# A change to a kernel

A Trainium2 kernel in raw Bass. Each change is traced through the code before it is run; then its result is given, and at the end why.

## The inputs

From the reference program:

~~~python
kernel_name = 'mk_adaln_d1_jaxref_r4_1d2b17'
_drawn_inputs = setup_inputs
def setup_inputs(seed: int=0):
    np.random.seed(seed)
    _w = jnp.asarray
    def _L0_attn_setup():
        import jax, jax.numpy as jnp
        import numpy as np
        HIDDEN = 1024
        HEAD_DIM = 128
        N_Q_HEADS = 32
        N_KV_HEADS = 8
        SLIDING_WINDOW = 256
        ROPE_THETA = 10000.0
        BATCH, SEQ = (1, 512)
        def _rope(t, pos):
            d = t.shape[-1]
            half = d // 2
            inv_freq = ROPE_THETA ** (-jnp.arange(half, dtype=jnp.float32) / half)
            ang = pos[:, None].astype(jnp.float32) * inv_freq[None, :]
            cos = jnp.cos(ang)[None, :, None, :]
            sin = jnp.sin(ang)[None, :, None, :]
            t1, t2 = (t[..., :half], t[..., half:])
            return jnp.concatenate([t1 * cos - t2 * sin, t1 * sin + t2 * cos], axis=-1)
        key = jax.random.key(seed)
        ks = jax.random.split(key, 5)
        w_scale = HIDDEN ** (-0.5)
        return {'x': jax.random.normal(ks[0], (BATCH, SEQ, HIDDEN), jnp.float32), 'wq': jax.random.normal(ks[1], (HIDDEN, N_Q_HEADS * HEAD_DIM), jnp.float32) * w_scale, 'wk': jax.random.normal(ks[2], (HIDDEN, N_KV_HEADS * HEAD_DIM), jnp.float32) * w_scale, 'wv': jax.random.normal(ks[3], (HIDDEN, N_KV_HEADS * HEAD_DIM), jnp.float32) * w_scale, 'wo': jax.random.normal(ks[4], (N_Q_HEADS * HEAD_DIM, HIDDEN), jnp.float32) * w_scale}
    _L0_attn_in = _L0_attn_setup()
    def _L0_ffn_setup():
        import jax, jax.numpy as jnp
        import numpy as np
        N_EXPERTS = 8
        TOP_K = 2
        D_MODEL = 1024
        RANK = 64
        key = jax.random.key(seed)
        k0, k1, k2, k3 = jax.random.split(key, 4)
        inputs = jax.random.normal(k0, (4, 512, D_MODEL), dtype=jnp.float32)
        gate_w = jax.random.normal(k1, (N_EXPERTS, D_MODEL), dtype=jnp.float32) * 0.02
        lora_A = jax.random.normal(k2, (N_EXPERTS, RANK, D_MODEL), dtype=jnp.float32) * 0.02
        lora_B = jax.random.normal(k3, (N_EXPERTS, D_MODEL, RANK), dtype=jnp.float32) * 0.02
        return {'inputs': inputs, 'gate_w': gate_w, 'lora_A': lora_A, 'lora_B': lora_B}
    _L0_ffn_in = _L0_ffn_setup()
    _L0_c = _w((lambda *s: np.random.randn(*s).astype(np.float32) * 0.05)(4, 1024))
    _L0_wmod = _w((lambda *s: np.random.randn(*s).astype(np.float32) * 0.05)(1024, 6 * 1024) * 1024 ** (-0.5))
    _d = {'L0_attn_x': _L0_attn_in['x'], 'L0_attn_wq': _L0_attn_in['wq'], 'L0_attn_wk': _L0_attn_in['wk'], 'L0_attn_wv': _L0_attn_in['wv'], 'L0_attn_wo': _L0_attn_in['wo'], 'L0_ffn_gate_w': _L0_ffn_in['gate_w'], 'L0_ffn_lora_A': _L0_ffn_in['lora_A'], 'L0_ffn_lora_B': _L0_ffn_in['lora_B'], 'L0_c': _L0_c, 'L0_wmod': _L0_wmod}
    _x0 = _d['L0_attn_x']
    _d['L0_attn_x'] = jax.random.normal(jax.random.fold_in(jax.random.key(seed), 1), (4, 512, 1024), dtype=_x0.dtype)
    del _x0
    return _d
def setup_inputs(seed=0):
    import zlib
    import numpy as np
    out = dict(_drawn_inputs(seed))
    spreads = {}
    factors = {'L0_ffn_gate_w': 3.524, 'L0_ffn_lora_A': 3.049, 'L0_ffn_lora_B': 3.055}
    for name, (base, spread) in spreads.items():
        noise = np.random.default_rng([zlib.crc32(name.encode()), seed]).standard_normal(out[name].shape)
        drawn = base * np.exp(spread * noise) if base else spread * noise
        out[name] = jnp.asarray(drawn.astype(out[name].dtype))
    for name, factor in factors.items():
        out[name] = (out[name] * factor).astype(out[name].dtype)
    return out
~~~

## The kernel

This version passes the check below. Parts that the changes do not touch are left out, as marked.

~~~python
from contextlib import ExitStack
import numpy as np
import concourse.bass as bass
from concourse import mybir
F32 = mybir.dt.float32
F32R = mybir.dt.float32r
U32 = mybir.dt.uint32
ALU = mybir.AluOpType
ACT = mybir.ActivationFunctionType
P = 128
BATCH, SEQ, D = 4, 512, 1024
HEADS, KV = 32, 8
GQ = HEADS // KV
HD = 128
WINDOW = 256
KT = D // P
QT = SEQ // P
UNITS = QT * GQ
SCALE = HD ** -0.5
EPS = 1e-5
E, R = 8, 64
ET = E * R // P
TILES = BATCH * QT
FAR = 3.0e38
NEG = -3.0e38
GROUPS = BATCH * KV
NC = 10
FAST_N = 256
LA = 3
LAG = 3
V_TURN = LA + 2
def key_tiles(i):
    return list(range(max(0, i - WINDOW // P), i + 1))
def constants():
    half = HD // 2
    inv = (np.float32(10000.0) ** (-np.arange(half, dtype=np.float32) / np.float32(half))).astype(np.float32)
    ang = inv[:, None] * np.arange(SEQ, dtype=np.float32)[None, :]
    cos, sin = np.cos(ang).astype(np.float32), np.sin(ang).astype(np.float32)
    p, j = np.arange(P)[:, None], np.arange(P)[None, :]
    mask = np.zeros((P, 3 * P), np.float32)
    mask[:, :P][~(j > p)] = NEG
    mask[:, 2 * P:][~(j <= p)] = NEG
    return {
        "cos": np.concatenate([cos, cos]),
        "sin": np.concatenate([-sin, sin]),
        "mask": mask,
        "ident": np.eye(P, dtype=np.float32),
        "iota": np.tile(np.arange(E, dtype=np.float32), (P, 1)),
    }
def adaln_block(nc, x, wq, wk, wv, wo, gate_wT, lora_aT, lora_bT, c, wmod, cos, sin, mask, ident, iota, out):
    x_rows = x.rearrange("b s d -> (b s) d")
    out_rows = out.rearrange("b s d -> (b s) d")
    mod_d = nc.dram_tensor("mod_scratch", (6 * BATCH, D), F32, kind="Internal").ap()
    x1_d = nc.dram_tensor("x1_scratch", (BATCH * SEQ, D), F32, kind="Internal").ap()
    with ExitStack() as top:
        def sb(stack, name, shape, dt=F32):
            return stack.enter_context(nc.sbuf_tensor(name, shape, dt))
        def sem(name):
            return top.enter_context(nc.semaphore(name))
        bank = [top.enter_context(nc.psum_tensor(f"bank{i}", [P, 512], F32)) for i in range(8)]
        ident_t = sb(top, "ident_t", [P, P])
# ... lines 62 to 68 left out
        s_id = sem("s_id")
        def plain(ins):
            return ins.wait_op(s_id, 16, "sem-ge")
        s_wm = [sem(f"s_wm{i}") for i in range(4)]
# ... lines 73 to 77 left out
        LNB = [5, 6, 3, 4, 7]
        LATE = (2, 5, 3, 4)
        LATE_BANK = [7, 5, 7, 5]
        SLICES = len(LATE) * KT
        def late_slice(eng, i):
            part, k = LATE[i // KT], i % KT
            eng.dma_start(acc[:, i % 4, :], wmod[k * P:(k + 1) * P, part * D:(part + 1) * D]).then_inc(s_wp[i % 4], 16)
        def p0_sp(eng):
            eng.dma_start(c_in[:], c.rearrange("b (k p) -> (b k) p", p=P)).then_inc(s_c0, 16)
            eng.dma_start(ident_t[:], ident).then_inc(s_id, 16)
            load_chunk(eng, 0, 5, 0)
            for k in range(KT):
# ... lines 90 to 110 left out
        def p0_act(eng):
            eng.wait_ge(s_c0, 16)
            eng.activation(c_sig[:], c_in[:], ACT.Exp, scale=-1.0).then_inc(s_sig, 1)
            first_chunk(eng, False)
            act_ln_sqrt(eng, 0)
            for j in (0, 1, 2):
                act_chunk(eng, 0, j)
            eng.wait_ge(s_mm0, KT)
            eng.activation(swapped[0][:], bank[2][:], ACT.Copy).then_inc(s_mr0, 1)
            for k in range(KT):
                act_ln_chunk(eng, 0, k, LNB[k % 5])
                if k in (3, 5):
                    act_chunk(eng, 0, 3 if k == 3 else 4)
            act_rope(eng, 0, 0)
            act_chunk(eng, 0, 5)
            for r in range(1, 1 + GQ):
                act_rope(eng, 0, r)
                if r >= 3:
                    q = r - 3
                    eng.wait_ge(s_gs, q + 1)
                    for j in range(4):
                        eng.dma_start(mod_d[LATE[q] * BATCH:(LATE[q] + 1) * BATCH, j * 256:(j + 1) * 256],
                                      mrow[q][32 * j:32 * j + BATCH, :]).then_inc(s_md[q], 16)
            for q in (2, 3):
                eng.wait_ge(s_mm1, KT * (q + 1))
                eng.wait_ge(s_md[q - 2], 64)
                eng.activation(mrow[q % 2][:], bank[LATE_BANK[q]][:, 0:256], ACT.Copy).then_inc(s_mr1, 1)
        def dve_late_gate(eng, q):
            raw = bank[LATE_BANK[q]][:, 0:256]
            eng.wait_ge(s_mm1, KT * (q + 1))
            v = 5 * q
            eng.tensor_scalar(mabs[:], raw, -1.0, None, ALU.mult).then_inc(s_gt, 1)
            eng.tensor_scalar(msgn[:], raw, 0.0, 2.0, ALU.is_ge, ALU.mult).then_inc(s_gt, 1)
            eng.wait_ge(s_gt, v + 2)
            eng.tensor_tensor(mabs[:], mabs[:], raw, ALU.max).then_inc(s_gt, 1)
            eng.tensor_scalar(msgn[:], msgn[:], -1.0, None, ALU.add).then_inc(s_gt, 1)
            eng.wait_ge(s_gt, v + 4)
            eng.tensor_scalar(mabs[:], mabs[:], 0.25, None, ALU.max).then_inc(s_gt, 1)
            eng.wait_ge(s_gt, v + 5)
            eng.tensor_tensor(mrow[q][:], msgn[:], mabs[:], ALU.mult).then_inc(s_gs, 1)
        def dve_late_columns(eng, q):
            s = LATE[q] % 3
            eng.wait_ge(s_mt1, q - 1)
            src = bank[6][:, 0:256].rearrange("p (c j q) -> p j c q", c=2, j=4)
            for j in range(4):
                dst = modT[1][:, :, s, 2 * j:2 * j + 2].rearrange("p b c -> p c b")
                eng.tensor_scalar(dst, src[:, j, :, 0:BATCH], float(s), None, ALU.add).then_inc(s_mod1, 1)
        def p0_dve(eng):
            eng.memset(cT[:], 0.0).then_inc(s_sil, 1)
            eng.wait_ge(s_sig, 1)
            eng.tensor_scalar(c_sig[:], c_sig[:], 1.0, None, ALU.add).then_inc(s_sil, 1)
            eng.wait_ge(s_sil, 2)
            eng.reciprocal(c_sig[:], c_sig[:]).then_inc(s_sil, 1)
            eng.wait_ge(s_sil, 3)
            eng.tensor_tensor(c_in[:], c_in[:], c_sig[:], ALU.mult).then_inc(s_sil, 1)
            eng.wait_ge(s_ct, 1)
            eng.tensor_copy(cT[:, :, 0:BATCH], bank[1][:, 0:KT * BATCH].rearrange("p (b k) -> p k b", b=BATCH)).then_inc(s_ctc, 1)
# ... lines 168 to 171 left out
            for s in range(2):
                for j in range(2):
                    dst = modT[0][:, :, s, 4 * j:4 * j + 4].rearrange("p b c -> p c b")
                    eng.tensor_scalar(dst, src[:, 2 * s + j, :, 0:BATCH], float(s), None, ALU.add).then_inc(s_mod0, 1)
            eng.wait_ge(s_mod0, 4)
            dve_ln_mod(eng, 0)
            for k in range(KT):
                dve_ln_chunk(eng, 0, k)
            eng.wait_ge(s_cst, 48)
            for r in range(1 + GQ):
                dve_rope(eng, 0, r)
                if r in (2, 4):
                    dve_late_gate(eng, r // 2 - 1)
            for q in (2, 3):
                dve_late_columns(eng, q)
            eng.wait_ge(s_mod1, 8)
            eng.wait_ge(s_mm1, SLICES)
            eng.memset(acc[:], 0.0).then_inc(s_acc0, 1)
        def pe_late_slices(eng, first, last):
            for i in range(first, last):
                q, k = divmod(i, KT)
                if k == 0 and q == 0:
                    eng.wait_ge(s_h, KT)
                if k == 0 and q >= 2:
                    eng.wait_ge(s_gs, q - 1)
                eng.wait_ge(s_wp[i % 4], 16 * (i // 4 + 1))
                for j in range(4):
                    m = eng.matmul(bank[LATE_BANK[q]][32 * j:32 * j + 32, 0:256], cT[:, k, :], acc[:, i % 4, j * 256:(j + 1) * 256],
                                   start=k == 0, stop=k == KT - 1)
                m.then_inc(s_mm1, 1)
        def pe_late_turn(eng, q):
            eng.wait_ge(s_mr1, q - 1)
            if q == 3:
                eng.wait_ge(s_mod1, 4)
            for cc in range(2):
                m = eng.transpose(bank[6][:, cc * P:(cc + 1) * P], mrow[q % 2][:, cc * P:(cc + 1) * P], ident_t[:])
            m.then_inc(s_mt1, 1)
        def p0_pe(eng):
            eng.wait_ge(s_id, 16)
            eng.wait_ge(s_sil, 4)
            eng.transpose(bank[1][:, 0:KT * BATCH], c_in[:], ident_t[0:KT * BATCH, 0:KT * BATCH]).then_inc(s_ct, 1)
            eng.wait_ge(s_ctc, 1)
            for k in range(KT):
# ... lines 215 to 227 left out
            for k in range(KT):
# ... lines 229 to 234 left out
                if k == KT - 1:
                    mk.then_inc(s_proj, 1)
                mq = mm3(eng, bank[1][:], sl(w_q, lambda t: t[:, k, 0:HD]), sl(hT, lambda t: t[:, k, :]), k == 0, k == KT - 1)
            mq.then_inc(s_proj, 1)
            pe_late_slices(eng, 0, 4)
            for h in range(1, GQ):
# ... lines 241 to 249 left out
        p1 = ExitStack()
        def sl(pair, f):
            return tuple(f(t) for t in pair)
        def split_pair(stack, name, shape):
            return sb(stack, name + "_hi", shape, F32R), sb(stack, name + "_lo", shape, F32R)
# ... lines 255 to 262 left out
        w_v = split_pair(p1, "w_v", [P, KT, HD])
        hT = split_pair(p1, "hT", [P, KT, SEQ])
        acc = sb(p1, "acc", [P, QT, D])
        stage = [sb(p1, f"stage{i}", [P, 1024]) for i in range(2)]
        swapped = [sb(p1, f"swapped{i}", [P, SEQ]) for i in range(2)]
# ... lines 268 to 271 left out
            cT = sb(a, "cT", [P, KT, 32])
# ... lines 273 to 275 left out
        prob = sb(p1, "prob", [P, GQ, 3 * P])
        cos_t = sb(p1, "cos_t", [P, SEQ])
        sin_t = sb(p1, "sin_t", [P, SEQ])
        mask_t = sb(p1, "mask_t", [P, 3 * P])
        nbias = sb(p1, "nbias", [P, UNITS])
        rowsum = sb(p1, "rowsum", [P, UNITS])
        rrow = sb(p1, "rrow", [P, UNITS])
# ... lines 283 to 295 left out
        s_proj = sem("s_proj")
        s_wo = sem("s_wo")
        s_act = sem("s_act")
        s_dve = sem("s_dve")
        s_swp = sem("s_swp"); s_rs = sem("s_rs"); s_ra = sem("s_ra"); s_rh = sem("s_rh")
        s_qk = sem("s_qk")
        s_vt = sem("s_vt"); s_vh = sem("s_vh"); s_v = sem("s_v")
        s_S = sem("s_S"); s_msk = sem("s_msk"); s_exp = sem("s_exp"); s_rl = sem("s_rl"); s_nrm = [sem(f"s_nrm{h}") for h in range(GQ)]
        s_T = sem("s_T"); s_pth = sem("s_pth"); s_ptl = sem("s_ptl"); s_pv = sem("s_pv"); s_oh = sem("s_oh"); s_ol = sem("s_ol")
# ... lines 305 to 308 left out
        LN_STEPS = 3 * QT + 8
        s_wor = sem("s_wor"); s_st2 = sem("s_st2")
        def bank_free(eng, n, name):
            before = {"Q1": 1, "Q2": 2, "Q3": 3, "V": 4}
            if name in before:
                eng.wait_ge(s_rs, 5 * n + before[name])
        def chunk_source(j, g):
            if j == 0 or j == 5:
                w = wv if j == 0 else wk
                return w[:, bass.ds(g * HD, HD)].rearrange("(k p) n -> p k n", p=P), "p (k n) -> p k n", dict(n=HD)
            if j <= 4:
                k = 2 * (j - 1)
                return wq[k * P:(k + 2) * P, bass.ds(g * GQ * HD, GQ * HD)].rearrange("(k p) n -> p k n", p=P), "p (k n) -> p k n", dict(k=2)
            return wo[bass.ds(g * GQ * HD + (j - 6) * HD, HD), :], None, None
        def load_chunk(eng, slot, j, g):
            src, pat, kw = chunk_source(j, g)
            dst = stage[slot][:]
            if pat:
                dst = dst.rearrange(pat, **kw)
            eng.dma_start(dst, src).then_inc(s_stage[slot], 16)
        def p1_sp(eng):
            with eng.Fori(1, GROUPS) as n:
                for j in range(NC):
                    eng.wait_ge(s_split, 10 * n + j + 1)
                    load_chunk(eng, (1 + j) % 2, j, (n + 1) % KV if j == 5 else n % KV)
        s_hi = sem("s_hi")
        def chunk(j):
# ... lines 336 to 347 left out
            return slot, dst, src
        def act_chunk(eng, n, j):
            slot, dst, src = chunk(j)
            if j == 0:
                eng.wait_ge(s_proj, 6 * n + 1)
            elif j == 5:
                eng.wait_ge(s_proj, 6 * n + 2)
            elif j == 6:
                eng.wait_ge(s_wo, 8 * n + 1)
            eng.wait_ge(s_stage[slot], 16 * (5 * n + (1 + j) // 2 + 1))
            eng.activation(dst[0], src, ACT.Copy).then_inc(s_hi, 1)
        def pool_chunk(eng, n, j):
            slot, dst, src = chunk(j)
            eng.wait_ge(s_hi, 10 * n + j + 2)
            eng.tensor_tensor(dst[1], src, dst[0].bitcast(F32), ALU.subtract).then_inc(s_split, 1)
        def first_chunk(eng, pool):
            slot, dst, src = chunk(5)
            if pool:
                eng.wait_ge(s_hi, 1)
                eng.tensor_tensor(dst[1], src, dst[0].bitcast(F32), ALU.subtract).then_inc(s_split, 1)
            else:
                eng.wait_ge(s_stage[slot], 16)
                eng.activation(dst[0], src, ACT.Copy).then_inc(s_hi, 1)
        def p1_pool(eng):
            first_chunk(eng, True)
            with eng.Fori(0, GROUPS) as n:
                for j in range(NC):
                    pool_chunk(eng, n, j)
        def mm3(eng, o, st, mv_, start, stop):
            eng.matmul(o, st[0], mv_[0], start=start, stop=False)
            eng.matmul(o, st[0], mv_[1], start=False, stop=False)
            return eng.matmul(o, st[1], mv_[0], start=False, stop=stop)
        def pe_project(eng, n, name, w, cols, bk, waits, late=None):
            bank_free(eng, n, name)
            for k in range(KT):
                if k in waits:
                    eng.wait_ge(*waits[k])
                m = mm3(eng, bank[bk][:], sl(w, lambda t: t[:, k, cols]), sl(hT, lambda t: t[:, k, :]), k == 0, k == KT - 1)
                if k == KT - 1:
                    m.then_inc(s_proj, 1)
                if late is not None and k % 4 == 3:
                    pe_late_slices(eng, late + k // 2 - 1, late + k // 2 + 1)
        SBANK = [bank[2], bank[3], bank[4]]
        def pe_wo(eng, n, half):
            t, c = divmod(half, 2)
            if half == 0:
                eng.wait_ge(s_split, 10 * n + 12)
            if c == 0:
                eng.wait_ge(s_ol, QT * n + t + 1)
            if half >= 3:
                eng.wait_ge(s_wor, 8 * n + half - 1)
            for h in range(GQ):
                m = mm3(eng, SBANK[half % 3][:], sl(qo, lambda q: q[:, h, t * P:(t + 1) * P]),
                        sl(w_o, lambda w: w[:, h, c * 512:(c + 1) * 512]), h == 0, h == GQ - 1)
            m.then_inc(s_wo, 1)
        OBANK = [bank[7], bank[1]]
        def pe_scores(eng, n, u):
            i, h = divmod(u, GQ)
            kts = key_tiles(i)
            if i == 0:
                eng.wait_ge(s_qk, 5 * n + 2 + h)
            if u >= 3:
                eng.wait_ge(s_msk, UNITS * n + u - 2)
            cols = max(P * len(kts), FAST_N)
            mm3(eng, SBANK[u % 3][:, 0:cols], sl(qo, lambda q: q[:, h, i * P:(i + 1) * P]),
                sl(kt_, lambda k: k[:, kts[0] * P:kts[0] * P + cols]), True, True).then_inc(s_S, 1)
        def pe_turn(eng, n, u):
            eng.wait_ge(s_nrm[u % GQ], QT * n + u // GQ + 1)
            if u >= 2:
                eng.wait_ge(s_ptl, UNITS * n + u - 1)
            for b in range(len(key_tiles(u // GQ))):
                m = eng.transpose(bank[5 + u % 2][:, b * P:(b + 1) * P], prob[:, u % GQ, b * P:(b + 1) * P], ident_t[:])
            m.then_inc(s_T, 1)
        def pe_values(eng, n, i):
            eng.wait_ge(s_ptl, UNITS * n + GQ * (i + 1))
            if i == 0:
                eng.wait_ge(s_v, n + 2)
            elif i >= 2:
                eng.wait_ge(s_ol, QT * n + i - 1)
            kts = key_tiles(i)
            for b, kt in enumerate(kts):
                m = mm3(eng, OBANK[i % 2][:], sl(v_, lambda v: v[:, kt, :]), sl(pT[i % 2], lambda p: p[:, b, :]), b == 0, b == len(kts) - 1)
            m.then_inc(s_pv, 1)
        K_AT = (1, 2, 3, 5, 7, 12, 13, 14)
        def pe_attention(eng, n, next_k):
            for u in range(UNITS):
                if u + LA < UNITS:
                    pe_scores(eng, n, u + LA)
                if next_k and u in K_AT:
                    k = K_AT.index(u)
                    if k == 0:
                        eng.wait_ge(s_split, 10 * n + 8)
                    m = mm3(eng, bank[0][:], sl(w_k, lambda t: t[:, k, :]), sl(hT, lambda t: t[:, k, :]), k == 0, k == KT - 1)
                    if k == KT - 1:
                        m.then_inc(s_proj, 1)
                pe_turn(eng, n, u)
                if u == 1:
                    eng.wait_ge(s_act, 7 * n + 6)
                    for t in range(QT):
                        m = eng.transpose(bank[7][:, t * P:(t + 1) * P], swapped[1][:, t * P:(t + 1) * P], ident_t[:])
                    m.then_inc(s_vt, 1)
                if u % GQ == 1 and GQ < u < UNITS - GQ:
                    pe_values(eng, n, u // GQ - 1)
            for i in (QT - 2, QT - 1):
                pe_values(eng, n, i)
        def pe_first_k(eng, n, b):
            eng.wait_ge(s_wor, 8 * n + 1)
            eng.wait_ge(s_split, 10 * n + 2)
            for k in range(KT):
                eng.wait_ge(s_h, KT * b + k + 1)
                m = mm3(eng, bank[0][:], sl(w_k, lambda t: t[:, k, :]), sl(hT, lambda t: t[:, k, :]), k == 0, k == KT - 1)
            m.then_inc(s_proj, 1)
        def pe_qv(eng, n):
            for h in range(GQ):
                waits = {2 * q: (s_split, 10 * n + 4 + q) for q in range(4)} if h == 0 else {}
                pe_project(eng, n, f"Q{h}", w_q, slice(h * HD, (h + 1) * HD), 1 - h % 2, waits)
            eng.wait_ge(s_wor, 8 * n + 1)
            for u in range(LA):
                pe_scores(eng, n, u)
            pe_project(eng, n, "V", w_v, slice(0, HD), 1, {})
        def pe_ln_chunk(eng, b1, k, bk, depth=2):
            if k == 0:
                eng.wait_ge(s_xn, QT * b1 + QT)
            if k >= depth:
                eng.wait_ge(s_lna, KT * b1 + k - depth + 1)
            for t in range(QT):
                m = eng.transpose(bank[bk][:, t * P:(t + 1) * P], xb[:, t, k * P:(k + 1) * P], ident_t[:])
            m.then_inc(s_lnT, 1)
# ... lines 476 to 489 left out
        def pe_groups(eng, b):
            with eng.Fori(1, KV) as g:
                n = b * KV + g
                pe_attention(eng, n - 1, True)
                for half in range(8):
                    pe_wo(eng, n - 1, half)
                pe_qv(eng, n)
            pe_attention(eng, b * KV + (KV - 1), False)
        OUT_STEP = {GQ * i + GQ + 1 + LAG: i for i in range(QT - 2)}
        def act_rope(eng, n, r):
            slot = r % 2
            eng.wait_ge(s_dve, 5 * n + r + 1)
            if r >= 2:
                eng.wait_ge(s_qk, 5 * n + r - 1)
            half = HD // 2
            bk = bank[0 if r % 2 == 0 else 1]
            eng.activation(swapped[slot][0:half, :], bk[half:HD, :], ACT.Copy)
            eng.activation(swapped[slot][half:HD, :], bk[0:half, :], ACT.Copy).then_inc(s_act, 1)
            if r:
                act_chunk(eng, n, 5 + r)
            dst = kt_[0][:] if r == 0 else qo[0][:, r - 1, :]
            eng.wait_ge(s_ra, 5 * n + r + 1)
            eng.activation(dst, rotated[slot][:], ACT.Copy).then_inc(s_rh, 1)
        def act_project(eng, n, batch_done=None):
            early = 2 if batch_done is None else 4
            for j in range(early):
                act_chunk(eng, n, j)
            act_rope(eng, n, 0)
            for j in range(early, 6):
                act_chunk(eng, n, j)
            if batch_done is not None:
                act_store_x1(eng, batch_done)
            for r in range(1, 1 + GQ):
                act_rope(eng, n, r)
        def act_attention(eng, n, b):
            for s in range(UNITS + LAG):
                if s == LA:
                    eng.wait_ge(s_proj, 6 * n + 7)
                    eng.wait_ge(s_qk, 5 * n + 4)
                    eng.activation(swapped[1][:], bank[1][:], ACT.Copy).then_inc(s_act, 1)
                if s == V_TURN:
                    eng.wait_ge(s_vt, n + 1)
                    eng.activation(v_[0][:], bank[7][:].rearrange("p (t d) -> p t d", d=HD), ACT.Copy).then_inc(s_act, 1)
                u = s - LAG
                if 0 <= u < UNITS:
                    i, h = divmod(u, GQ)
                    eng.wait_ge(s_T, UNITS * n + u + 1)
                    if h == 0 and i >= 2:
                        eng.wait_ge(s_pv, QT * n + i - 1)
                    if u == 0:
                        eng.wait_ge(s_x1, 16 * QT * b + 16)
                        eng.wait_ge(s_st2, STATS2 * b)
                    nk = len(key_tiles(i))
                    eng.activation(pT[i % 2][0][:, 0:nk, h * P:(h + 1) * P],
                                   bank[5 + u % 2][:, 0:nk * P].rearrange("p (b q) -> p b q", q=P), ACT.Copy).then_inc(s_pth, 1)
                if s < UNITS:
                    w = P * len(key_tiles(s // GQ))
                    tile = prob[:, s % GQ, 0:w]
                    eng.wait_ge(s_msk, UNITS * n + s + 1)
                    eng.activation(tile, tile, ACT.Exp, bias=nbias[:, s:s + 1], scale=-1.0,
                                   accum_out=rowsum[:, s:s + 1]).then_inc(s_exp, 1)
                if s in OUT_STEP:
                    act_outputs(eng, n, OUT_STEP[s])
            for i in (QT - 2, QT - 1):
                act_outputs(eng, n, i)
        def act_outputs(eng, n, i):
            eng.wait_ge(s_pv, QT * n + i + 1)
            eng.activation(qo[0][:, :, i * P:(i + 1) * P], OBANK[i % 2][:].rearrange("p (h q) -> p h q", q=P), ACT.Copy).then_inc(s_oh, 1)
        def act_load_x(eng, b, tiles):
            for t in tiles:
                eng.dma_start(xb[:, t, :], x_rows[bass.ds(b * SEQ + t * P, P), :]).then_inc(s_xb[t], 16)
        def act_ln_sqrt(eng, b1):
            eng.wait_ge(s_ln, LN_STEPS * b1 + LN_VAR)
            eng.activation(lnv[:, 1, :], lnv[:, 0, :], ACT.Sqrt).then_inc(s_sq, 1)
        def act_ln_chunk(eng, b1, k, bk):
            eng.wait_ge(s_lnT, KT * b1 + k + 1)
            if k == 0:
                eng.wait_ge(s_mc1, b1 + 1)
            if k >= 2:
                eng.wait_ge(s_h, KT * b1 + k - 1)
            eng.activation(rotated[k % 2][:], bank[bk][:], ACT.Identity, bias=modcur[:, 0, 0, k:k + 1],
                           scale=modcur[:, 0, 1, k:k + 1]).then_inc(s_lna, 1)
            eng.wait_ge(s_lna, KT * b1 + k + 1)
            eng.activation(hT[0][:, k, :], rotated[k % 2][:], ACT.Copy).then_inc(s_lnh, 1)
        def p1_act(eng):
            last = BATCH - 1
# ... lines 576 to 587 left out
        def act_groups(eng, b):
            with eng.Fori(1, KV) as g:
                n = b * KV + g
                act_attention(eng, n - 1, b)
                act_project(eng, n)
            act_attention(eng, b * KV + (KV - 1), b)
        def act_load_ga(eng, b):
            eng.dma_start(ga_t[:], mod_d[bass.ds(2 * BATCH + b, 1), :].broadcast_to([P, D])).then_inc(s_ga, 16)
        def act_store_x1(eng, b):
            for t in range(QT):
                eng.wait_ge(s_fin, 2 * QT * b + 2 * t + 2)
                eng.dma_start(x1_d[bass.ds(b * SEQ + t * P, P), :], xb[:, t, :]).then_inc(s_x1, 16)
        LN_VAR = 3 * QT + 1
        def dve_rope(eng, n, r):
            slot = r % 2
            bk = bank[0 if r % 2 == 0 else 1]
            eng.wait_ge(s_proj, 6 * n + 2 + r)
            eng.tensor_tensor(rotated[slot][:], bk[:], cos_t[:], ALU.mult).then_inc(s_dve, 1)
            eng.wait_ge(s_act, 7 * n + r + 1)
            eng.tensor_tensor(swapped[slot][:], swapped[slot][:], sin_t[:], ALU.mult).then_inc(s_rs, 1)
            eng.wait_ge(s_rs, 5 * n + r + 1)
            eng.wait_ge(s_dve, 5 * n + r + 1)
            eng.tensor_tensor(rotated[slot][:], rotated[slot][:], swapped[slot][:], ALU.add).then_inc(s_ra, 1)
            eng.wait_ge(s_rh, 5 * n + r + 1)
            eng.wait_ge(s_ra, 5 * n + r + 1)
            hi, lo = (kt_[0][:], kt_[1][:]) if r == 0 else (qo[0][:, r - 1, :], qo[1][:, r - 1, :])
            eng.tensor_tensor(lo, rotated[slot][:], hi.bitcast(F32), ALU.subtract).then_inc(s_qk, 1)
        def dve_wo(eng, n, half):
            t, cc = divmod(half, 2)
            eng.wait_ge(s_wo, 8 * n + half + 2)
            a = acc[:, t, cc * 512:(cc + 1) * 512]
            eng.tensor_tensor(a, SBANK[half % 3][:], a, ALU.add).then_inc(s_wor, 1)
        def dve_outputs(eng, n, i):
            eng.wait_ge(s_oh, QT * n + i + 1)
            o = OBANK[i % 2][:].rearrange("p (h q) -> p h q", q=P)
            eng.tensor_tensor(qo[1][:, :, i * P:(i + 1) * P], o, qo[0][:, :, i * P:(i + 1) * P].bitcast(F32),
                              ALU.subtract).then_inc(s_ol, 1)
        def dve_attention(eng, n):
            for s in range(UNITS + LAG):
                if s < UNITS:
                    w = P * len(key_tiles(s // GQ))
                    eng.wait_ge(s_S, UNITS * n + s + 1)
                    if s >= GQ:
                        eng.wait_ge(s_T, UNITS * n + s - GQ + 1)
                    plain(eng.tensor_tensor_reduce(prob[:, s % GQ, 0:w], SBANK[s % 3][:, 0:w], mask_t[:, 3 * P - w:3 * P], -SCALE, FAR,
                                             ALU.add, ALU.min, nbias[:, s:s + 1])).then_inc(s_msk, 1)
                if 1 <= s < UNITS + 1:
                    eng.wait_ge(s_exp, UNITS * n + s)
                    eng.reciprocal(rrow[:, s - 1:s], rowsum[:, s - 1:s]).then_inc(s_rl, 1)
                u = s - LAG
                if 0 <= u < UNITS:
                    i, h = divmod(u, GQ)
                    nk = len(key_tiles(i))
                    eng.wait_ge(s_pth, UNITS * n + u + 1)
                    hi, lo = (p[:, 0:nk, h * P:(h + 1) * P] for p in pT[i % 2])
                    eng.tensor_tensor(lo, bank[5 + u % 2][:, 0:nk * P].rearrange("p (b q) -> p b q", q=P), hi.bitcast(F32),
                                      ALU.subtract).then_inc(s_ptl, 1)
                if 1 <= s < UNITS + 1:
                    eng.wait_ge(s_rl, UNITS * n + s)
                    tile = prob[:, (s - 1) % GQ, 0:P * len(key_tiles((s - 1) // GQ))]
                    eng.tensor_scalar(tile, tile, rrow[:, s - 1:s], None, ALU.mult).then_inc(s_nrm[(s - 1) % GQ], 1)
                if s == V_TURN:
                    eng.wait_ge(s_act, 7 * n + 7)
                    eng.tensor_tensor(v_[1][:], bank[7][:].rearrange("p (t d) -> p t d", d=HD), v_[0][:].bitcast(F32),
                                      ALU.subtract).then_inc(s_v, 1)
                if s - 1 in OUT_STEP:
                    dve_outputs(eng, n, OUT_STEP[s - 1])
            for i in (QT - 2, QT - 1):
                dve_outputs(eng, n, i)
        def ln_ops(eng, xt, st, mv_, lv, steps, base, semaphore, ntile, wait_x, wait_sq, fill):
            cnt = [0]
            def do(ins):
                cnt[0] += 1
                ins.then_inc(semaphore, 1)
            def after():
                eng.wait_ge(semaphore, base + cnt[0])
# ... lines 664 to 681 left out
        def dve_ln_mod(eng, b):
            eng.tensor_copy(modcur[:, 0, :, :], modT[0][:, bass.ds(b, 1), :, :].rearrange("p o s k -> p (o s) k")).then_inc(s_mc1, 1)
        def dve_ln_stats(eng, b1, xloads, fill):
            ln_ops(eng, lambda t: xb[:, t, :], stats, mv, lnv, LN_STEPS, LN_STEPS * b1, s_ln, QT,
                   lambda t: eng.wait_ge(s_xb[t], 16 * xloads), lambda: eng.wait_ge(s_sq, b1 + 1), fill)
        def dve_ln_normalise(eng, b1):
            for t in range(QT):
                eng.tensor_scalar(xb[:, t, :], xb[:, t, :], lnv[:, 3, t:t + 1], lnv[:, 5, t:t + 1], ALU.mult, ALU.add).then_inc(s_xn, 1)
        def dve_ln_chunk(eng, b1, k):
            eng.wait_ge(s_lnh, KT * b1 + k + 1)
            eng.tensor_tensor(hT[1][:, k, :], rotated[k % 2][:], hT[0][:, k, :].bitcast(F32), ALU.subtract).then_inc(s_h, 1)
        def p1_dve(eng):
            last = BATCH - 1
# ... lines 695 to 721 left out
        def dve_groups(eng, b):
            with eng.Fori(1, KV) as g:
                n = b * KV + g
                dve_attention(eng, n - 1)
                eng.wait_ge(s_acc0, b + 1)
                dve_wo(eng, n - 1, 0)
                dve_rope(eng, n, 0)
                for half in range(1, 8):
                    dve_wo(eng, n - 1, half)
                for r in range(1, 1 + GQ):
                    dve_rope(eng, n, r)
            dve_attention(eng, b * KV + (KV - 1))
        def dve_residual(eng, b, t, xloads):
            if t == 0:
                eng.wait_ge(s_ga, 16 * b + 16)
            eng.wait_ge(s_wor, 8 * (KV * (b + 1) - 1) + 2 * t + 3)
            eng.tensor_tensor(acc[:, t, :], acc[:, t, :], ga_t[:], ALU.mult).then_inc(s_fin, 1)
            eng.wait_ge(s_fin, 2 * QT * b + 2 * t + 1)
            eng.wait_ge(s_xb[t], 16 * xloads)
            eng.tensor_tensor(xb[:, t, :], xb[:, t, :], acc[:, t, :], ALU.add).then_inc(s_fin, 1)
# ... lines 742 to 778 left out
        LAST = GROUPS - 1
        CHAIN = 8
        GATE = 2 * QT + 11
        def sp_x1(eng, t):
            if t == BATCH - 1:
                eng.wait_ge(s_x3, 16 * QT)
            else:
                eng.wait_ge(s_x1, 16 * QT * (t + 1) + 16)
            eng.dma_start(x1s[t % 2][:], x1_d[t * SEQ:(t + 1) * SEQ, :].rearrange("(i p) d -> p i d", p=P)).then_inc(u_x[t % 2], 16)
        def sp_gb(eng, t):
            eng.dma_start(gb[t % 2][:], mod_d[5 * BATCH + t:5 * BATCH + t + 1, :].broadcast_to([P, D])).then_inc(u_gb[t % 2], 16)
# ... lines 790 to 823 left out
        def act_sqrt2(eng, r):
            cols = slice(0, QT * (BATCH - 1)) if r == 0 else slice(QT * (BATCH - 1), QT * BATCH)
            eng.wait_ge(u_ln, CHAIN * r + 1)
            eng.activation(lnv2[:, 1, cols], lnv2[:, 0, cols], ACT.Sqrt).then_inc(u_sq, 1)
        def act_normalise2(eng, t):
            eng.wait_ge(u_x[t % 2], 16 * (t // 2 + 1))
            eng.wait_ge(u_ln, CHAIN if t < BATCH - 1 else 2 * CHAIN)
            if t:
                eng.wait_ge(u_lnT, KT * t)
            for i in range(QT):
                g = t * QT + i
                ins = eng.activation(xn[:, i, :], x1s[t % 2][:, i, :], ACT.Identity, bias=lnv2[:, 5, g:g + 1], scale=lnv2[:, 3, g:g + 1])
            ins.then_inc(u_xn, 1)
        def act_ln2_chunk(eng, t, k):
            v = KT * t + k
            eng.wait_ge(u_lnT, v + 1)
            if v >= 2:
                eng.wait_ge(u_h2, v - 1)
            eng.activation(hf[k % 2][:], bank[6 + k % 2][:], ACT.Identity, bias=modT[1][:, t, 0, k:k + 1],
                           scale=modT[1][:, t, 1, k:k + 1]).then_inc(u_aff, 1)
            eng.wait_ge(u_aff, v + 1)
            eng.activation(h2_hi[k][:], hf[k % 2][:], ACT.Copy).then_inc(u_lnh, 1)
        def act_a_hi(eng, c):
            eng.activation(aT_hi[:, 2 * c:2 * c + 2, :], a_raw[:, 2 * c:2 * c + 2, :], ACT.Copy).then_inc(u_ah, 1)
        def act_u(eng, t, i):
            g = t * QT + i
            eng.wait_ge(u_TU, g + 1)
            if g >= 3:
                eng.wait_ge(u_Y, 2 * (g - 2))
            eng.activation(usT[g % 3][0][:], bank[5][:].rearrange("p (c q) -> p c q", q=P), ACT.Copy).then_inc(u_uh, 1)
# ... lines 854 to 902 left out
        def dve_stats2(eng, t, src, dst, base):
            eng.wait_ge(s_st2, base)
            plain(eng.bn_stats(st2[:, t, 0, :], src[:, 0:512])).then_inc(s_st2, 1)
            eng.bn_stats(st2[:, t, 1, :], src[:, 512:1024]).then_inc(s_st2, 1)
            eng.wait_ge(s_st2, base + 2)
            plain(eng.bn_aggr(dst, st2[:, t, :, :].rearrange("p a s -> p (a s)"))).then_inc(s_st2, 1)
# ... lines 909 to 929 left out
        def dve_h2(eng, t, k):
            eng.wait_ge(u_lnh, KT * t + k + 1)
            eng.tensor_tensor(h2_lo[k][:], hf[k % 2][:], h2_hi[k][:].bitcast(F32), ALU.subtract).then_inc(u_h2, 1)
# ... lines 933 to 935 left out
            def do(ins):
                cnt[0] += 1
                ins.then_inc(u_gate, 1)
            def after():
                eng.wait_ge(u_gate, base + cnt[0])
# ... lines 941 to 965 left out
        def dve_us(eng, t, i):
            g = t * QT + i
            eng.wait_ge(u_U, g + 1)
            if g >= 2:
                eng.wait_ge(u_TU, g - 1)
            eng.tensor_tensor(us[i % 2][:], bank[2 + i % 2][:].rearrange("p (e r) -> p e r", r=R),
                              wfull[:, i, :].unsqueeze(2).broadcast_to([P, E, R]), ALU.mult).then_inc(u_us, 1)
        def dve_u(eng, t, i):
            g = t * QT + i
            eng.wait_ge(u_uh, g + 1)
            eng.tensor_tensor(usT[g % 3][1][:], bank[5][:].rearrange("p (c q) -> p c q", q=P), usT[g % 3][0][:].bitcast(F32),
                              ALU.subtract).then_inc(u_ul, 1)
        def dve_y(eng, t, i, half):
            g = t * QT + i
            cs = slice(half * 512, (half + 1) * 512)
            eng.wait_ge(u_gb[t % 2], 16 * (t // 2 + 1))
            eng.wait_ge(u_Y, 2 * g + half + 1)
            if g >= 2:
                eng.wait_ge(u_out[i % 2], 16 * (g // 2))
            y = yo[i % 2][:, cs]
            eng.tensor_tensor(y, bank[half][:], gb[t % 2][:, cs], ALU.mult).then_inc(u_y, 1)
            if g == TILES - 1:
                eng.wait_ge(u_y, 2 * g + half + 1)
                eng.tensor_tensor(y, y, x1s[t % 2][:, i, cs], ALU.add).then_inc(u_yl, 1)
# ... lines 990 to 1024 left out
        def pe_ln2_chunk(eng, t, k):
            v = KT * t + k
            if k == 0:
                eng.wait_ge(u_xn, t + 1)
                if t == 0:
                    eng.wait_ge(s_ptl, UNITS * GROUPS)
                    eng.wait_ge(s_ol, QT * GROUPS)
            if v >= 2:
                eng.wait_ge(u_aff, v - 1)
            for i in range(QT):
                m = eng.transpose(bank[6 + k % 2][:, i * P:(i + 1) * P], xn[:, i, k * P:(k + 1) * P], ident_t[:])
            m.then_inc(u_lnT, 1)
        def pe_gate(eng, t, k):
            eng.wait_ge(u_h2, KT * t + k + 1)
            if k == 0:
                if t:
                    eng.wait_ge(u_us, QT * t)
                else:
                    eng.wait_ge(s_wor, 8 * LAST + 7)
                    eng.wait_ge(u_gl, 1)
            m = mm3(eng, bank[4][0:E, :], sl(gT, lambda g: g[:, k, :]), (h2_hi[k][:], h2_lo[k][:]), k == 0, k == KT - 1)
            if k == KT - 1:
                m.then_inc(u_G, 1)
# ... lines 1048 to 1063 left out
        def pe_turn_u(eng, t, i):
            g = t * QT + i
            eng.wait_ge(u_us, g + 1)
            if g:
                eng.wait_ge(u_ul, g)
            for cc in range(ET):
                m = eng.transpose(bank[5][:, cc * P:(cc + 1) * P], us[i % 2][:, 2 * cc:2 * cc + 2, :].rearrange("p e r -> p (e r)"), ident_t[:])
            m.then_inc(u_TU, 1)
        def pe_down(eng, t, i, half):
            g = t * QT + i
            if g == 0:
                eng.wait_ge(u_bl, ET)
            if half == 0:
                eng.wait_ge(u_ul, g + 1)
            if g:
                eng.wait_ge(u_y, 2 * (g - 1) + half + 1)
            ds_ = slice(half * 512, (half + 1) * 512)
            for cc in range(ET):
                m = mm3(eng, bank[half][:], sl(usT[g % 3], lambda u: u[:, cc, :]), (bT_hi[:, cc, ds_], bT_lo[:, cc, ds_]), cc == 0, cc == ET - 1)
            m.then_inc(u_Y, 1)
# ... lines 1084 to 1107 left out
        def _(eng):
            p0_sp(eng)
            p1_sp(eng)
            p2_sp(eng)
        @block.gpsimd
        def _(eng):
            eng.sem_inc(s_split, 1)
            p1_pool(eng)
            p2_pool(eng)
        @block.scalar
        def _(eng):
            eng.sem_inc(s_x1, 16)
            act_load_x(eng, 0, range(QT))
            p0_act(eng)
            p1_act(eng)
            p2_act(eng)
        @block.vector
        def _(eng):
            eng.sem_inc(s_v, 1)
            eng.sem_inc(s_wor, 1)
            p0_dve(eng)
            p1_dve(eng)
            p2_dve(eng)
        @block.tensor
        def _(eng):
            eng.sem_inc(s_proj, 1)
            eng.sem_inc(s_wo, 1)
            p0_pe(eng)
            p1_pe(eng)
            p2_pe(eng)
_INS = {"L0_attn_x": "x", "L0_attn_wq": "wq", "L0_attn_wk": "wk", "L0_attn_wv": "wv", "L0_attn_wo": "wo",
        "L0_ffn_gate_w": "gate_wT", "L0_ffn_lora_A": "lora_aT", "L0_ffn_lora_B": "lora_bT", "L0_c": "c", "L0_wmod": "wmod"}
def turned(name, a):
    if name == "gate_wT":
        return np.ascontiguousarray(a.T.reshape(KT, P, E).transpose(1, 0, 2))
    if name == "lora_aT":
        return np.ascontiguousarray(a.reshape(E * R, D).T.reshape(KT, P, E * R).transpose(1, 0, 2))
    if name == "lora_bT":
        return np.ascontiguousarray(a.transpose(0, 2, 1).reshape(ET, P, D).transpose(1, 0, 2))
    return np.ascontiguousarray(a)
def kernel(**inputs):
# ... lines 1149 to 1153 left out
    for name, a in given.items():
        arrays[f"in_{name}"] = a
        args[name] = nc.dram_tensor(f"in_{name}", a.shape, mybir.dt.from_np(a.dtype), kind="ExternalInput").ap()
    args["out"] = nc.dram_tensor("out", (BATCH, SEQ, D), F32, kind="ExternalOutput").ap()
# ... lines 1158 to 1161 left out
~~~

## The check

Each version is built for the chip and then run in the instruction-level simulator with its race detector on. The run must end, and the outputs must be finite and agree with the reference within bounds. A version can fail by a data race, a semaphore race, a deadlock, NaN or inf, wrong values, a read of memory that it has not written, or a refusal by the build. The simulator fills memory that was never written with NaN and refuses most reads of bytes that still belong to an earlier tile.

## Change 1, to the kernel above

~~~diff
--- before.py
+++ after.py
@@ -29,6 +29,8 @@
 LA = 3
 LAG = 3
 V_TURN = LA + 2
+EARLY = 2
+V_SPLIT = 5
 def key_tiles(i):
     return list(range(max(0, i - WINDOW // P), i + 1))
 def constants():
@@ -124,7 +126,7 @@
             act_rope(eng, 0, 0)
             act_chunk(eng, 0, 5)
             for r in range(1, 1 + GQ):
-                act_rope(eng, 0, r)
+                act_rope(eng, 0, r, False)
                 if r >= 3:
                     q = r - 3
                     eng.wait_ge(s_gs, q + 1)
@@ -135,6 +137,8 @@
                 eng.wait_ge(s_mm1, KT * (q + 1))
                 eng.wait_ge(s_md[q - 2], 64)
                 eng.activation(mrow[q % 2][:], bank[LATE_BANK[q]][:, 0:256], ACT.Copy).then_inc(s_mr1, 1)
+            for u in range(EARLY):
+                act_exp(eng, 0, u)
         def dve_late_gate(eng, q):
             raw = bank[LATE_BANK[q]][:, 0:256]
             eng.wait_ge(s_mm1, KT * (q + 1))
@@ -179,14 +183,18 @@
                 dve_ln_chunk(eng, 0, k)
             eng.wait_ge(s_cst, 48)
             for r in range(1 + GQ):
-                dve_rope(eng, 0, r)
+                dve_rope(eng, 0, r, False)
                 if r in (2, 4):
                     dve_late_gate(eng, r // 2 - 1)
             for q in (2, 3):
                 dve_late_columns(eng, q)
             eng.wait_ge(s_mod1, 8)
             eng.wait_ge(s_mm1, SLICES)
+            for u in range(EARLY + 1):
+                dve_mask(eng, 0, u)
             eng.memset(acc[:], 0.0).then_inc(s_acc0, 1)
+            for u in range(EARLY):
+                dve_recip(eng, 0, u)
         def pe_late_slices(eng, first, last):
             for i in range(first, last):
                 q, k = divmod(i, KT)
@@ -373,6 +381,8 @@
             with eng.Fori(0, GROUPS) as n:
                 for j in range(NC):
                     pool_chunk(eng, n, j)
+                for u in range(UNITS):
+                    pool_normalise(eng, n, u)
         def mm3(eng, o, st, mv_, start, stop):
             eng.matmul(o, st[0], mv_[0], start=start, stop=False)
             eng.matmul(o, st[0], mv_[1], start=False, stop=False)
@@ -428,11 +438,15 @@
             for b, kt in enumerate(kts):
                 m = mm3(eng, OBANK[i % 2][:], sl(v_, lambda v: v[:, kt, :]), sl(pT[i % 2], lambda p: p[:, b, :]), b == 0, b == len(kts) - 1)
             m.then_inc(s_pv, 1)
-        K_AT = (1, 2, 3, 5, 7, 12, 13, 14)
+        K_AT = (0, 1, 2, 3, 5, 7, 12, 13)
         def pe_attention(eng, n, next_k):
             for u in range(UNITS):
-                if u + LA < UNITS:
-                    pe_scores(eng, n, u + LA)
+                pe_turn(eng, n, u)
+                if u == 1:
+                    eng.wait_ge(s_act, 7 * n + 6)
+                    for t in range(QT):
+                        m = eng.transpose(bank[7][:, t * P:(t + 1) * P], swapped[1][:, t * P:(t + 1) * P], ident_t[:])
+                    m.then_inc(s_vt, 1)
                 if next_k and u in K_AT:
                     k = K_AT.index(u)
                     if k == 0:
@@ -440,12 +454,8 @@
                     m = mm3(eng, bank[0][:], sl(w_k, lambda t: t[:, k, :]), sl(hT, lambda t: t[:, k, :]), k == 0, k == KT - 1)
                     if k == KT - 1:
                         m.then_inc(s_proj, 1)
-                pe_turn(eng, n, u)
-                if u == 1:
-                    eng.wait_ge(s_act, 7 * n + 6)
-                    for t in range(QT):
-                        m = eng.transpose(bank[7][:, t * P:(t + 1) * P], swapped[1][:, t * P:(t + 1) * P], ident_t[:])
-                    m.then_inc(s_vt, 1)
+                if u + LA < UNITS:
+                    pe_scores(eng, n, u + LA)
                 if u % GQ == 1 and GQ < u < UNITS - GQ:
                     pe_values(eng, n, u // GQ - 1)
             for i in (QT - 2, QT - 1):
@@ -462,9 +472,14 @@
                 waits = {2 * q: (s_split, 10 * n + 4 + q) for q in range(4)} if h == 0 else {}
                 pe_project(eng, n, f"Q{h}", w_q, slice(h * HD, (h + 1) * HD), 1 - h % 2, waits)
             eng.wait_ge(s_wor, 8 * n + 1)
-            for u in range(LA):
+            for u in range(EARLY):
                 pe_scores(eng, n, u)
-            pe_project(eng, n, "V", w_v, slice(0, HD), 1, {})
+            bank_free(eng, n, "V")
+            for k in range(KT):
+                if k == V_SPLIT:
+                    pe_scores(eng, n, EARLY)
+                m = mm3(eng, bank[1][:], sl(w_v, lambda t: t[:, k, :]), sl(hT, lambda t: t[:, k, :]), k == 0, k == KT - 1)
+            m.then_inc(s_proj, 1)
         def pe_ln_chunk(eng, b1, k, bk, depth=2):
             if k == 0:
                 eng.wait_ge(s_xn, QT * b1 + QT)
@@ -496,20 +511,31 @@
                 pe_qv(eng, n)
             pe_attention(eng, b * KV + (KV - 1), False)
         OUT_STEP = {GQ * i + GQ + 1 + LAG: i for i in range(QT - 2)}
-        def act_rope(eng, n, r):
+        def act_rope(eng, n, r, early=True):
             slot = r % 2
-            eng.wait_ge(s_dve, 5 * n + r + 1)
+            eng.wait_ge(s_proj, 6 * n + 2 + r)
             if r >= 2:
                 eng.wait_ge(s_qk, 5 * n + r - 1)
             half = HD // 2
             bk = bank[0 if r % 2 == 0 else 1]
             eng.activation(swapped[slot][0:half, :], bk[half:HD, :], ACT.Copy)
             eng.activation(swapped[slot][half:HD, :], bk[0:half, :], ACT.Copy).then_inc(s_act, 1)
-            if r:
+            if 1 <= r < GQ:
                 act_chunk(eng, n, 5 + r)
+            if r == GQ and early:
+                for u in range(EARLY):
+                    act_exp(eng, n, u)
             dst = kt_[0][:] if r == 0 else qo[0][:, r - 1, :]
             eng.wait_ge(s_ra, 5 * n + r + 1)
             eng.activation(dst, rotated[slot][:], ACT.Copy).then_inc(s_rh, 1)
+            if r == GQ - 1:
+                act_chunk(eng, n, NC - 1)
+        def act_exp(eng, n, u):
+            w = P * len(key_tiles(u // GQ))
+            tile = prob[:, u % GQ, 0:w]
+            eng.wait_ge(s_msk, UNITS * n + u + 1)
+            eng.activation(tile, tile, ACT.Exp, bias=nbias[:, u:u + 1], scale=-1.0,
+                           accum_out=rowsum[:, u:u + 1]).then_inc(s_exp, 1)
         def act_project(eng, n, batch_done=None):
             early = 2 if batch_done is None else 4
             for j in range(early):
@@ -542,12 +568,8 @@
                     nk = len(key_tiles(i))
                     eng.activation(pT[i % 2][0][:, 0:nk, h * P:(h + 1) * P],
                                    bank[5 + u % 2][:, 0:nk * P].rearrange("p (b q) -> p b q", q=P), ACT.Copy).then_inc(s_pth, 1)
-                if s < UNITS:
-                    w = P * len(key_tiles(s // GQ))
-                    tile = prob[:, s % GQ, 0:w]
-                    eng.wait_ge(s_msk, UNITS * n + s + 1)
-                    eng.activation(tile, tile, ACT.Exp, bias=nbias[:, s:s + 1], scale=-1.0,
-                                   accum_out=rowsum[:, s:s + 1]).then_inc(s_exp, 1)
+                if EARLY <= s < UNITS:
+                    act_exp(eng, n, s)
                 if s in OUT_STEP:
                     act_outputs(eng, n, OUT_STEP[s])
             for i in (QT - 2, QT - 1):
@@ -598,16 +620,23 @@
                 eng.wait_ge(s_fin, 2 * QT * b + 2 * t + 2)
                 eng.dma_start(x1_d[bass.ds(b * SEQ + t * P, P), :], xb[:, t, :]).then_inc(s_x1, 16)
         LN_VAR = 3 * QT + 1
-        def dve_rope(eng, n, r):
+        def dve_rope(eng, n, r, early=True):
             slot = r % 2
             bk = bank[0 if r % 2 == 0 else 1]
+            if r == GQ and early:
+                for u in range(EARLY):
+                    dve_mask(eng, n, u)
             eng.wait_ge(s_proj, 6 * n + 2 + r)
+            eng.wait_ge(s_act, 7 * n + r + 1)
             eng.tensor_tensor(rotated[slot][:], bk[:], cos_t[:], ALU.mult).then_inc(s_dve, 1)
-            eng.wait_ge(s_act, 7 * n + r + 1)
             eng.tensor_tensor(swapped[slot][:], swapped[slot][:], sin_t[:], ALU.mult).then_inc(s_rs, 1)
             eng.wait_ge(s_rs, 5 * n + r + 1)
             eng.wait_ge(s_dve, 5 * n + r + 1)
             eng.tensor_tensor(rotated[slot][:], rotated[slot][:], swapped[slot][:], ALU.add).then_inc(s_ra, 1)
+            if r == GQ and early:
+                for u in range(EARLY):
+                    dve_recip(eng, n, u)
+                dve_mask(eng, n, EARLY)
             eng.wait_ge(s_rh, 5 * n + r + 1)
             eng.wait_ge(s_ra, 5 * n + r + 1)
             hi, lo = (kt_[0][:], kt_[1][:]) if r == 0 else (qo[0][:, r - 1, :], qo[1][:, r - 1, :])
@@ -622,18 +651,26 @@
             o = OBANK[i % 2][:].rearrange("p (h q) -> p h q", q=P)
             eng.tensor_tensor(qo[1][:, :, i * P:(i + 1) * P], o, qo[0][:, :, i * P:(i + 1) * P].bitcast(F32),
                               ALU.subtract).then_inc(s_ol, 1)
+        def dve_mask(eng, n, u):
+            w = P * len(key_tiles(u // GQ))
+            eng.wait_ge(s_S, UNITS * n + u + 1)
+            if u >= GQ:
+                eng.wait_ge(s_T, UNITS * n + u - GQ + 1)
+            plain(eng.tensor_tensor_reduce(prob[:, u % GQ, 0:w], SBANK[u % 3][:, 0:w], mask_t[:, 3 * P - w:3 * P], -SCALE, FAR,
+                                     ALU.add, ALU.min, nbias[:, u:u + 1])).then_inc(s_msk, 1)
+        def dve_recip(eng, n, u):
+            eng.wait_ge(s_exp, UNITS * n + u + 1)
+            eng.reciprocal(rrow[:, u:u + 1], rowsum[:, u:u + 1]).then_inc(s_rl, 1)
+        def pool_normalise(eng, n, u):
+            eng.wait_ge(s_rl, UNITS * n + u + 1)
+            tile = prob[:, u % GQ, 0:P * len(key_tiles(u // GQ))]
+            plain(eng.tensor_scalar(tile, tile, rrow[:, u:u + 1], None, ALU.mult)).then_inc(s_nrm[u % GQ], 1)
         def dve_attention(eng, n):
-            for s in range(UNITS + LAG):
+            for s in range(EARLY + 1, UNITS + LAG):
                 if s < UNITS:
-                    w = P * len(key_tiles(s // GQ))
-                    eng.wait_ge(s_S, UNITS * n + s + 1)
-                    if s >= GQ:
-                        eng.wait_ge(s_T, UNITS * n + s - GQ + 1)
-                    plain(eng.tensor_tensor_reduce(prob[:, s % GQ, 0:w], SBANK[s % 3][:, 0:w], mask_t[:, 3 * P - w:3 * P], -SCALE, FAR,
-                                             ALU.add, ALU.min, nbias[:, s:s + 1])).then_inc(s_msk, 1)
-                if 1 <= s < UNITS + 1:
-                    eng.wait_ge(s_exp, UNITS * n + s)
-                    eng.reciprocal(rrow[:, s - 1:s], rowsum[:, s - 1:s]).then_inc(s_rl, 1)
+                    dve_mask(eng, n, s)
+                if s < UNITS + 1:
+                    dve_recip(eng, n, s - 1)
                 u = s - LAG
                 if 0 <= u < UNITS:
                     i, h = divmod(u, GQ)
@@ -642,10 +679,6 @@
                     hi, lo = (p[:, 0:nk, h * P:(h + 1) * P] for p in pT[i % 2])
                     eng.tensor_tensor(lo, bank[5 + u % 2][:, 0:nk * P].rearrange("p (b q) -> p b q", q=P), hi.bitcast(F32),
                                       ALU.subtract).then_inc(s_ptl, 1)
-                if 1 <= s < UNITS + 1:
-                    eng.wait_ge(s_rl, UNITS * n + s)
-                    tile = prob[:, (s - 1) % GQ, 0:P * len(key_tiles((s - 1) // GQ))]
-                    eng.tensor_scalar(tile, tile, rrow[:, s - 1:s], None, ALU.mult).then_inc(s_nrm[(s - 1) % GQ], 1)
                 if s == V_TURN:
                     eng.wait_ge(s_act, 7 * n + 7)
                     eng.tensor_tensor(v_[1][:], bank[7][:].rearrange("p (t d) -> p t d", d=HD), v_[0][:].bitcast(F32),
~~~

### Trace

1. Hunks in order.
- Constants `EARLY = 2`, `V_SPLIT = 5`.
- p0_act: `act_rope(eng, 0, r, False)` for r≥1, then exps 0 and 1 at the end.
- p0_dve: ropes with False; masks 0..2 before the acc memset, reciprocals 0 and 1 after it.
- p1_pool: 16 `pool_normalise` per group after the ten chunks (prob, rrow, s_rl, s_nrm).
- pe_attention: K_AT starts at 0; the turn precedes the K matmul and the scores.
- pe_qv: scores 0 and 1, then V in bank 1 with score 2 before k=5.
- act_rope: waits s_proj instead of s_dve; exps 0, 1 inside r=4; chunk 9 moves to the end of r=3.
- act_attention: exps from s=2.
- dve_rope: s_act wait moves ahead of the rotated multiply; masks and reciprocals inside r=4.
- dve_attention: starts at s=3; the normalise leaves DVE.

2. Are counts still whole? Masks 0,1,2 come in rope 4 (or p0) and 3..15 in the loop: 16 s_msk. Reciprocals 0,1 come early; then s=3 gives 2 and s=16 gives 15: 16 s_rl, ascending. Exps 0,1 early, 2..15 in attention. ptl uses u=s-3, so s=3..18 gives 0..15. V_TURN=5 and DVE output steps 9 and 13 are inside the range. Each s_nrm[h] gets four increments per group, now all from Pool. Chunks 6,7,8 run in ropes 1,2,3 and chunk 9 after rope 3, so s_hi order is unchanged.

3. Bank 0 or 1 collision, ACT against DVE, with s_dve gone? ACT waits `s_proj, 6*n+2+r` and increments s_act after the second half. DVE now waits `s_act, 7*n+r+1` before it reads `bk`. The two reads are serial, in the opposite order. PE refills a bank after s_rs, whose instruction follows the rotated multiply on DVE's FIFO.

4. What else did the s_dve wait protect? ACT writes swapped[slot]. For r≥2, `s_qk, 5*n+r-1` ends rope r-2. For r=0 the last DVE reader is rope 4 of n-1; ACT there waited `s_ra, 5*n+r+1`, which comes after the add reading swapped[0]. For r=1 the last reader is PE's V transpose, and ACT waited s_vt in attention n-1. In group 0, swapped[0]'s transposes precede s_mod0 and s_mc1, which ACT awaited in its LN chunks. Covered.

5. Cycle in rope 4? Take n=1. PE scores 0 and 1 need s_qk 7 and 8 (ropes 1, 2) and s_wor 9, all reached before DVE starts rope 4. DVE masks 0,1. ACT copies swapped (s_act 12), then waits s_msk 17 and 18, met without ACT. DVE then multiplies and adds (s_ra 10), then reciprocals wait s_exp 17, 18, which ACT issues before its s_ra wait. Mask 2 needs score 2: PE has bank 1 by s_rs 9 (rope 3), runs five V steps, needs s_qk 9, also rope 3. Nothing there awaits rope 4's `lo`. ACT then gives s_rh 10. No cycle.

6. K matmul at u=0 now comes before score 3, which used to bring `s_qk, 5*n+5` first. Is bank 0 free of rope 4? `pe_turn(eng, n, 0)` precedes it and waits s_nrm[0]; Pool waits s_rl; reciprocal 0 sits behind `s_ra`, whose add waited s_dve and s_rs, and DVE had waited s_act for ACT's reads. So the turn's wait orders the overwrite. In group 0 the reciprocals follow every rope. w_k is guarded by `s_split, 10*n+8`, chunk 5 of n, which Pool finishes before its normalises.

7. Steady attention, PE order turn u, K, score u+3. Turn 0 needs nrm 0 only. Score 3 needs rope 4 and msk 1. DVE s=3 masks 3, takes reciprocal 2 (exp 2 at ACT s=2), ptl 0 after ACT s=3. Turn 1 follows; its V transpose needs s_act 7n+6, given at ACT s=3 before anything later. Turn 2 needs nrm 2 and ptl 0, both from s=3. Middle: turn 8 needs reciprocal 8 at DVE s=9, whose mask needs score 9, issued after turn 6. Values at u=5 need ptl of unit 3, DVE s=6, mask 6 after turn 3. Last: turn 15 needs reciprocal 15 at s=16, with no mask left. The outputs at ACT s=8 need pv 1, issued at PE u=5. It advances.

8. Does Pool stall behind normalises? Iteration n's chunks come first, and ACT issues all ten in the ropes of group n, before attention n. The next chunks come only in act_project(n+1), when ACT has finished attention n and so all s_T and s_nrm. No cyclic dependence.

9. Memory around Pool. prob slot u is overwritten by mask u+4 after `s_T`; early masks of n+1 follow DVE's wait on s_pth of unit 15, hence T, hence nrm. rrow[:, u] is rewritten by the same chain, after Pool's read. rowsum is rewritten by ACT after s_msk, which follows the old reciprocal on DVE. nbias is rewritten after DVE awaited the old exps. Operands of the Pool tensor_scalar are fp32 SBUF with a [P,1] scalar; nothing is in PSUM, which the Trainium skill's PSUM page forbids to GpSimd. rrow comes from another engine through a semaphore, so the Q7 cores need no ordering among themselves.

10. Score banks 2,3,4 in pe_qv: halves 6,7,5 of wo used them; `s_wor, 8*n+1` covers all eight. Interleaving score 2 inside V's group is in bank 4 against bank 1, so has_written bits do not meet. w_v's split is covered by Q0's later split waits.

11. Group 0: banks 5 and 6 before turns. Bank 5's late copy was awaited by `s_mr1` in pe_late_turn; bank 6 is read by dve_late_columns, before the reciprocals that release Pool. Chunk 9 moved ahead of rope 4's copies; formerly it already preceded s_rh 5 and so gate 1. The p0_sp load order is left out, but no printed PE wait needs rope 4's s_act or s_rs early. p0_pe's scores and V lines are left out too; the diff leaves them unchanged, and masks 0..2 wait for s_S 1..3. Waiting for them before the memset delays s_acc0, which only the DVE wo step is printed to await.

12. Batch boundaries (p1_act, p1_dve, p1_pe) are left out; they would reach act_project, dve_rope and pe_qv with the default `early=True`, which match each other. Hidden p2 reuse of prob or rrow cannot be checked, though every Pool normalise ends before the last s_ptl.

13. Names: EARLY and V_SPLIT are globals; act_exp, dve_mask, dve_recip and pool_normalise are closures called only once the block runs, after their definition.

14. Weighing: no printed line yields a fault. The riskiest new access is the K matmul into bank 0 at u=0; the s_nrm wait in pe_turn closes it through Pool and the reciprocal's place after the add. The remaining risk lies in the omitted p0 and boundary lines. The forecast is that the version passes.

Verdict before the run: it passes the check (chance of passing: 83 in 100).

### Result

The version passed the check. It also gave the right result on a Trainium2 chip.

## Why change 1 passed

A near version failed with a data race:

~~~text
RaceCondition: Single-core race (core 0)
READ(cT) without proper synchronization with prior op WRITE(prob) which is DVE instruction #67, but this READ is only synchronized with DVE instructions through #64.
Prior Instruction I-2013 : DVE TENSOR_TENSOR_REDUCE_ADD_MIN wait:S[s_id]>=16 out=[dt.float32@prob_set+384:[[1536, 128], [1, 128]], dt.float32@nbias_set+1:[[16, 128], [1, 1]]] in=[dt.float32@bank3_set:[[512, 128], [1, 128]], dt.float32@mask_t_set+256:[[384, 128], [1, 128]], 300000000000000000000000000000000000000, -0.08838834764831845] isa_opcode=174 verify=True op_name=TENSOR_TENSOR_REDUCE_ADD_MIN rd1_en=True subdim=0 shape=CustomDveShape.TTSS imm2=0.0 row=1 perf_max=0 stateful=False 
[cut]
~~~

From that version to this one (the hunks that bear on the fault; 5 others are left out):

~~~diff
--- before.py
+++ after.py
@@ -182,5 +184,5 @@
             eng.wait_ge(s_cst, 48)
             for r in range(1 + GQ):
-                dve_rope(eng, 0, r)
+                dve_rope(eng, 0, r, False)
                 if r in (2, 4):
                     dve_late_gate(eng, r // 2 - 1)
@@ -189,5 +191,9 @@
             eng.wait_ge(s_mod1, 8)
             eng.wait_ge(s_mm1, SLICES)
+            for u in range(EARLY + 1):
+                dve_mask(eng, 0, u)
             eng.memset(acc[:], 0.0).then_inc(s_acc0, 1)
+            for u in range(EARLY):
+                dve_recip(eng, 0, u)
         def pe_late_slices(eng, first, last):
             for i in range(first, last):
@@ -615,8 +621,8 @@
                 eng.dma_start(x1_d[bass.ds(b * SEQ + t * P, P), :], xb[:, t, :]).then_inc(s_x1, 16)
         LN_VAR = 3 * QT + 1
-        def dve_rope(eng, n, r):
+        def dve_rope(eng, n, r, early=True):
             slot = r % 2
             bk = bank[0 if r % 2 == 0 else 1]
-            if r == GQ:
+            if r == GQ and early:
                 for u in range(EARLY):
                     dve_mask(eng, n, u)
~~~

The easiest place to break is the early masks of group 0. `cT` is allocated on stack `a`, and `prob` is allocated after it on `p1`; the near run's message reports a READ of `cT` against a WRITE of `prob`, so the two share bytes. PE reads `cT` in every late slice: `pe_late_slices` multiplies `cT[:, k, :]`, and `SLICES` is 4 × 8 = 32.

In the near version, `dve_rope(eng, 0, 4)` ran masks 0 and 1 inside the rope. By then DVE had waited only for gate 0's `s_mm1` count, 8. The message names the mask of unit 1: `prob_set+384`, `nbias_set+1`, bank3. The `cT` read is synchronized only through DVE #64, and the write is #67. The reader's instruction is cut; it is likely a late-slice matmul.

The passing version gives p0 `early=False` and issues `dve_mask(eng, 0, u)` after `eng.wait_ge(s_mm1, SLICES)`, so all 32 slices have read `cT` first. In the kernel before the change, the first mask was in `dve_attention`, behind that same wait. Groups 1 and up can mask inside rope 4 because that wait has already passed.

The deciding rule, from the code and the message: a new tile's first write must wait for another engine's last read of the earlier tile in those bytes.

The trace in hindsight. The outcome was reached without the deciding check. Steps 1 and 11 place the p0 masks before the memset but never ask what lived in `prob`'s bytes, and step 9 follows only `prob`'s own slots. The sharing with `cT`, and the `s_mm1` wait that closes it, appear nowhere.

Step 8 is false: "ACT issues all ten in the ropes of group n". `act_rope` issues chunks 6 to 9; chunks 0 to 5 come from `act_project` or `p0_act`. Its conclusion survives.

Steps 5, 6 and 7 hold on recount, and the run supports them: no deadlock (steps 5 and 7) and no race on bank 0 (step 6). Step 4's remark on `swapped[0]`'s transposes in group 0, and steps 11 and 12, rested on left-out lines; the pass settles their doubts for the check.

To carry over. When a change moves a tile's first write earlier, into a set-up phase, check which scoped tile held those bytes before, and that a wait for that tile's last reader stands ahead of the moved write.
